# A change to a kernel

A Trainium2 kernel in raw Bass. Each change is traced through the code before it is run; then its result is given, and at the end why.

## The inputs

From the reference program:

~~~python
kernel_name = 'mk_gps_d2_gnn_r16_2d9c27'
~~~

The reference program's inputs, by name, type and shape:

~~~text
x: float32 [625, 1024]
src: int32 [20625]
dst: int32 [20625]
edge_type_8: int32 [20625]
L0_gnn_weight: float32 [8, 1024, 1024]
L0_gnn_root: float32 [1024, 1024]
L0_gnn_bias: float32 [1024]
L0_gnn_w_gate: float32 [2048, 1024]
L0_gnn_b_gate: float32 [1024]
L0_mix_W_qkv: float32 [3072, 1024]
L0_mix_b_qkv: float32 [3072]
L0_mix_W_proj: float32 [1024, 1024]
L0_mix_b_proj: float32 [1024]
L0_mix_proj_mat: float32 [64, 64]
L0_ffn_ln_g: float32 [1024]
L0_ffn_ln_b: float32 [1024]
L0_ffn_w1: float32 [256, 1024]
L0_ffn_w2: float32 [1024, 256]
L1_gnn_W: float32 [1024, 1024]
L1_gnn_b: float32 [1024]
L1_mix_Wq: float32 [1024, 1024]
L1_mix_bq: float32 [1024]
L1_mix_Wk: float32 [1024, 1024]
L1_mix_bk: float32 [1024]
L1_mix_Wv: float32 [1024, 1024]
L1_mix_bv: float32 [1024]
L1_mix_Wo: float32 [1024, 1024]
L1_mix_bo: float32 [1024]
L1_mix_P: float32 [64, 64]
L1_ffn_Wg_s: float32 [128, 1024]
L1_ffn_Wu_s: float32 [128, 1024]
L1_ffn_Wd_s: float32 [1024, 128]
L1_ffn_Wg: float32 [8, 128, 1024]
L1_ffn_Wu: float32 [8, 128, 1024]
L1_ffn_Wd: float32 [8, 1024, 128]
L1_ffn_Wr: float32 [8, 1024]
L1_ffn_rb: float32 [8]
~~~

## The kernel

This version passes the check below. Parts that the changes do not touch are left out, as marked.

~~~python
import itertools
import numpy as np
import concourse.bass as bass
from concourse import mybir
from concourse.alu_op_type import AluOpType as ALU
F32 = mybir.dt.float32
F32R = mybir.dt.float32r
F16 = mybir.dt.float16
BF16 = mybir.dt.bfloat16
I32 = mybir.dt.int32
I16 = mybir.dt.int16
U16 = mybir.dt.uint16
ACT = mybir.ActivationFunctionType
AX = mybir.AxisListType
NODES, D = 625, 1024
P, T = 125, 5
KT = D // 128
# ... lines 18 to 27 left out
NP2 = 626
C1, C2 = 500, 125
H0, H1 = 313, 312
# ... lines 31 to 34 left out
G_PRE1 = 8
# ... lines 36 to 38 left out
NST = 4
NSL = 8
B_PRE0, B_PROJ0, B_PRE1, B_PROJ1, NBIAS = 0, 10, 12, 20, 22
def build(nc, a, out):
    PE, DVE, ALE, POOL, SP = nc.tensor, nc.vector, nc.scalar, nc.gpsimd, nc.sync
    sems = {}
    def S(name):
        if name not in sems:
            sems[name] = nc.alloc_semaphore(name)
        return sems[name]
# ... lines 49 to 54 left out
    def at(name, shape, dt, offset):
        return nc.alloc_sbuf_tensor_at(name, shape, dt, offset=offset)
    R_STREAM = region(NST * 2048 + 2 * NSL * 2048)
    R_XT = region(2 * KT * NP2 * 4)
    R_A = region(50176)
    R_XN = region(2 * T * D * 2)
    R_NAT = region(T * D * 4)
    R_RING = region(T * 2048)
    R_EXTRA = region(20480)
    R_CONST = region(6144)
    R_SMALL = region(2560)
    R_KV = region(1184)
    w_stage = at("w_stage", [128, NST, 512], F32, R_STREAM)
    w_hi = at("w_hi", [128, NSL, 512], F32R, R_STREAM + NST * 2048)
    w_lo = at("w_lo", [128, NSL, 512], F32R, R_STREAM + NST * 2048 + NSL * 2048)
    xt_hi = at("xt_hi", [128, KT, NP2], F32R, R_XT)
    xt_lo = at("xt_lo", [128, KT, NP2], F32R, R_XT + KT * NP2 * 4)
# ... lines 72 to 75 left out
    ps = nc.alloc_psum_tensor("ps", [128, 8, 512], F32)
# ... lines 77 to 83 left out
    ident = const("ident", [128, 128], F32)
# ... lines 85 to 89 left out
    zero = const("zero", [128, 1], F32)
# ... lines 91 to 95 left out
    def small(name, shape, dt):
        o = spl[0]
        n = int(np.prod(shape[1:])) * mybir.dt.size(dt)
        spl[0] += n + (-n) % 32
        assert spl[0] <= R_SMALL + 2560, name
        return at(name, shape, dt, o)
# ... lines 102 to 111 left out
    rgam = small("rgam", [128, 2], F32)
    qcur = small("qcur", [128, 1], I32)
    qcand = small("qcand", [128, 1], I32)
    q_rank, q_cand, q_took, q_top, q_part = (
        small(n, [128, 1], F32) for n in ("q_rank", "q_cand", "q_took", "q_top", "q_part"))
    qs = small("qs", [128, 1], F32)
    p_iota = small("p_iota", [128, 1], F32)
# ... lines 119 to 124 stand in the diff
    def meet():
        phase_no[0] += 1
        for n, e in lanes.items():
            e.drain().then_inc(S("ph_" + n), 1)
        for n, e in lanes.items():
            for o in lanes:
# ... lines 131 to 139 left out
    def dma(dst, src, name, eng=None):
        (eng or ALE).dma_start(dst, src).then_inc(S(name), 16)
        return (name, nxt(name, 16))
    def dma_after(mark, dst, src, name):
        ALE.wait_ge(S(mark[0]), mark[1])
        return dma(dst, src, name)
    def wait(eng, *marks):
        for name, v in marks:
            eng.wait_ge(S(name), v)
    stream = a["stream"]
    def load_chunk(c, q, shift=0):
# ... lines 151 to 156 stand in the diff
                load_chunk(i * NSL + q, q, shift)
# ... lines 158 to 164 stand in the diff
    bd = at("a0_bd", [128, 128], F32, R_KV + 544)
    for m in range(3):
        load_x(SP, m)
    for c in range(NST):
        load_chunk(c, c)
    for c in range(NST, NSL):
        load_chunk(c, c)
    for nm, dst in (("src", ed_src), ("dst", ed_dst), ("typ", ed_typ)):
        SP.dma_start(dst[:], a[nm].rearrange("(p c) -> p c", c=EC)).then_inc(S("ld_edges"), 16)
    SP.wait_ge(S("bd_zero"), 1)
    for i in range(2):
        SP.dma_start(bd[64 * i:64 * i + 64, 64 * i:64 * i + 64], a["pm0"]).then_inc(S("ld_bd"), 16)
# ... lines 177 to 190 left out
    POOL.sem_inc(S("split_done"), NST)
# ... lines 192 to 194 left out
    def split_chunk(c, q, turn):
        POOL.wait_ge(S(f"landed{q % NST}"), 16 * turn)
        POOL.wait_ge(S("w_used"), c + 1)
# ... lines 198 to 200 left out
        POOL.tensor_tensor(w_lo[:, q, :], w_stage[:, q % NST, :], w_hi[:, q, :].bitcast(F32),
                           ALU.subtract).then_inc(S("split_done"), 1)
# ... lines 203 to 208 left out
    def split_low(c, q):
        POOL.wait_ge(S("hi_done"), c + 1)
        POOL.tensor_tensor(w_lo[:, q, :], w_stage[:, q % NST, :], w_hi[:, q, :].bitcast(F32),
                           ALU.subtract).then_inc(S("split_done"), 1)
    for c in range(NSL):
        split_low(c, c)
    for g in range(G_PRE0 - 1):
        for m in range(T):
            POOL.wait_ge(S("bank_free"), (g + 1) * T + m + 1)
            POOL.dma_start(pre[g, m], ring[:, m, :]).then_inc(S(f"stpre0_{m}"), 16)
    POOL.wait_ge(S("split_done"), NST + C_BACK)
# ... lines 220 to 224 left out
    for g in range(2):
        POOL.dma_start(z[:, :, g * 512:(g + 1) * 512], pre[2 + g].rearrange("t p f -> p t f")).then_inc(S("ld_z"), 16)
    for c in range(C_PROJ + KT, C_L1):
        split_low(c, c % NSL)
    POOL.wait_ge(S("split_done"), NST + C_L1 + NSL)
# ... lines 230 to 232 left out
    def split_act(c):
        ALE.wait_ge(S(f"landed{c % NST}"), 16 * (c // NST + 1))
        ALE.wait_ge(S("w_used"), c + 1)
        ALE.activation(w_hi[:, c % NSL, :], w_stage[:, c % NST, :], ACT.Copy).then_inc(S("hi_done"), 1)
    def split_dve(c):
        DVE.wait_ge(S("hi_done"), c + 1)
        DVE.tensor_tensor(w_lo[:, c % NSL, :], w_stage[:, c % NST, :], w_hi[:, c % NSL, :].bitcast(F32),
                          ALU.subtract).then_inc(S("split_done"), 1)
    PE.sem_inc(S("w_used"), NSL)
    DVE.wait_ge(S("consts"), 1)
    DVE.tensor_copy(iota16[:], iota_i[:])
    DVE.tensor_scalar(iota1_16[:], iota_i[:], 1.0, None, ALU.add)
    DVE.tensor_copy(p_iota[:], p_iota_i[:])
# ... lines 246 to 251 stand in the diff
        for h in halves_:
            DVE.bn_stats(stats[:, m, h, :], src[:, m, h * 512:(h + 1) * 512])
    def ln_tile(src, dst, m):
        return DVE.tensor_scalar(dst[:, m, :], src[:, m, :], mv[:, m, 0:1], rs[:, m:m + 1], ALU.subtract, ALU.mult)
    def newton_rsqrt():
        DVE.reciprocal(rs[:], t5[:])
# ... lines 258 to 269 left out
    def transpose_split(src, width, nk, hi, lo):
        free = []
        for k in range(nk):
# ... lines 273 to 275 left out
            for m in range(T):
                dst = ps[0:width, b, m * P:(m + 1) * P] if m < 4 else ps[0:width, b + 1, 0:P]
# ... lines 278 to 281 left out
            mk = sig(ALE.activation(hi[0:width, k, C1:NODES], ps[0:width, b + 1, 0:C2], ACT.Copy), "tr_hi")
            wait(DVE, mk)
            DVE.tensor_tensor(lo[0:width, k, 0:C1], ps[0:width, b, 0:C1],
                              hi[0:width, k, 0:C1].bitcast(F32), ALU.subtract)
            free.append(sig(DVE.tensor_tensor(lo[0:width, k, C1:NODES], ps[0:width, b + 1, 0:C2],
                                              hi[0:width, k, C1:NODES].bitcast(F32), ALU.subtract), "tr_lo"))
    def three(dst, l_hi, l_lo, r_hi, r_lo, first, last):
# ... lines 289 to 302 stand in the diff
                    last.then_inc(S("w_used"), 1)
                elif k == KT - 1:
                    last.then_inc(S("bank_full"), 1)
                if between:
                    between(k, m)
    def dense_pe_rows(g, c0, g0):
        for m in range(T):
            PE.wait_ge(S("bank_free"), (g + g0) * T + m + 1)
            for k in range(KT):
                if m == 0:
                    PE.wait_ge(S("split_done"), NST + c0 + g * KT + k + 1)
                last = three(ps[0:P, m, :], xt_hi[:, k, m * P:(m + 1) * P], xt_lo[:, k, m * P:(m + 1) * P],
                             w_hi[:, k, :], w_lo[:, k, :], k == 0, k == KT - 1)
                if m == T - 1:
# ... lines 317 to 322 stand in the diff
            for m in rows:
                if k == 0:
                    PE.wait_ge(S("bank_free"), g0 * T + m + 1)
                last = three(ps[0:P, m, :], xt_hi[:, k, m * P:(m + 1) * P], xt_lo[:, k, m * P:(m + 1) * P],
                             w_hi[:, k, :], w_lo[:, k, :], k == 0, k == KT - 1)
                if m == T - 1:
                    last.then_inc(S("w_used"), 1)
                elif k == KT - 1:
                    last.then_inc(S("bank_full"), 1)
            behind(k)
    def wait_bank(eng, g, m, c0, g0):
        if m < T - 1:
            eng.wait_ge(S("bank_full"), (g + g0) * (T - 1) + m + 1)
        else:
            eng.wait_ge(S("w_used"), NSL + c0 + (g + 1) * KT)
    def dense_to_pre(groups, bias0, side):
        c0, g0 = done["chunks"], done["groups"]
        tag = f"pre{g0}"
        bias_t = at("bias_" + tag, [P, 512], F32, R_EXTRA)
        def load_bias(g):
            ALE.wait_ge(S("bank_free"), (g + g0) * T + T)
            ALE.dma_start(bias_t[:], a["bias"][bass.ds(g + bias0, 1), :].to_broadcast([P, 512])).then_inc(S("b" + tag), 16)
# ... lines 345 to 347 left out
        def evacuate(g):
            DVE.wait_ge(S("b" + tag), 16 * g + 16)
            for m in range(T):
                wait_bank(DVE, g, m, c0, g0)
                if g:
                    DVE.wait_ge(S(f"st{tag}_{m}"), 16 * g)
                DVE.tensor_tensor(ring[:, m, :], ps[0:P, m, :], bias_t[:], ALU.add).then_inc(S("bank_free"), 1)
        side(lambda g, between=None: dense_pe(g, c0, g0, between=between), evacuate, load_bias)
# ... lines 356 to 358 left out
    kv = at("a0_kv", [128, 130], F32, R_KV)
# ... lines 360 to 374 left out
    def newton_row(m):
        r, t, v_ = rs[:, m:m + 1], t5[:, m:m + 1], va[:, m:m + 1]
# ... lines 377 to 450 left out
    for rows in ((0, 1), (2, 3, 4)):
        if rows[0]:
            PE.wait_ge(S("x_low"), T)
        for k in range(KT):
            PE.wait_ge(S("split_done"), NST + k + 1)
            for m in rows:
                if k == 0:
                    PE.wait_ge(S("bank_free"), m + 1)
                last = three(ps[0:P, m, :], xt_hi[:, k, m * P:(m + 1) * P], xt_lo[:, k, m * P:(m + 1) * P],
# ... lines 460 to 665 left out
    def hist_pe_rest(g, gm):
        PE.wait_ge(S("hi_rest"), g + 2)
        for j in range(2):
            q = 2 * gm + j
            PE.matmul(group_banks(gm)[1], hot_row[q][:, 0:P], hot_col[q][:, C1:NB], start=(j == 0), stop=(j == 1),
                      skip_group_check=True).then_inc(S("hi_pe"), 1)
    def hist_pe(g, gm):
        hist_pe_rest(g - 1, (gm - 1) % 4)
        for j in range(2):
# ... lines 675 to 678 left out
            PE.matmul(group_banks(gm)[0], hot_row[q][:, 0:P], hot_col[q][:, 0:C1], start=(j == 0), stop=(j == 1),
                      skip_group_check=True)
    def beside(dense, evacuate, load_bias):
# ... lines 682 to 715 left out
        def scatter_step(i):
            def between(k, m):
                for j in range(sc_per):
                    if j * T // sc_per == m:
                        scatter_pe((i * KT + k) * sc_per + j, j)
# ... lines 721 to 766 left out
        def hist_step(h):
            def between(k, m):
                n = hist_of(h, k * T + m)
                if n is not None:
                    hist_pe(h * per + n, (h * per + n) % 4)
# ... lines 772 to 804 left out
    def last_evacuate(m):
        g = G_PRE0 - 1
        DVE.wait_ge(S("st_last"), 16)
        wait_bank(DVE, g, m, 0, 0)
        DVE.tensor_tensor(last_pre[:, m, :], last_pre[:, m, :], ps[0:P, m, :], ALU.add).then_inc(S("bank_free"), 1)
    mtmp = [at(f"mtmp{i}", [128, H0], F32, R_EXTRA + i * 1280) for i in range(4)]
# ... lines 811 to 817 stand in the diff
    mx = at("a0_mx", [P, 2, 2 * T], F32, R_EARLY + 2624)
    den = at("a0_den", [P, T, 2], F32, R_EARLY + 2720)
    eps_t = at("a0_eps", [P, 1], F32, R_EARLY + 2784)
    qft = qt[:, 0, :]
    ao = at("ao", [P, T, D], F32, R_A)
    x1 = at("x1", [P, T, D], F32, R_A + T * D * 4)
# ... lines 824 to 832 left out
    def load_head(eng, h, first=False):
        for i, dst in enumerate((qkf[:, 0], qkf[:, 1], vx[:, :, 0:128])):
# ... lines 835 to 839 left out
            eng.dma_start(dst, part).then_inc(S("a0_ld"), 16)
    SP.wait_ge(S("a_hi"), 1)
    for m in range(T):
        SP.wait_ge(S(f"stpre0_{m}"), 16 * (G_PRE0 - 2) + 16)
    load_head(SP, 0, first=True)
    for m in range(T):
        SP.wait_ge(S("bank_free"), G_PRE0 * T + m + 1)
        SP.dma_start(pre[G_PRE0 - 1, m], last_pre[:, m, :]).then_inc(S("st_last"), 16)
    SP.wait_ge(S("st_last"), 16 + 16 * T)
    for g in range(2):
        SP.dma_start(nat[:, :, g * 512:(g + 1) * 512], pre[g].rearrange("t p f -> p t f")).then_inc(S(f"ld_u{g}"), 16)
# ... lines 851 to 853 left out
    def sp_late(c):
        if c == C_PROJ - 4:
            SP.wait_ge(S("a0_st"), 16 * (REL - 1))
            SP.wait_ge(S("c_sum"), REL)
            SP.dma_start(ao[:, :, 0:7 * 128], ao_dram[:, :, 0:7 * 128]).then_inc(S("ld_ao"), 16)
        if C_PROJ - 3 <= c < C_PROJ + 2:
            m = c - (C_PROJ - 3)
            SP.dma_start(x1[:, m, :], a["x"][m * P:(m + 1) * P, :]).then_inc(S("ld_res"), 16)
        if c == C_PROJ + 2:
            SP.wait_ge(S("mt_ready"), 1 + 16 * REL)
            SP.dma_start(w1[:], a["w1t"]).then_inc(S("ld_w"), 16)
# ... lines 865 to 893 left out
    c0, g0 = done["chunks"], done["groups"]
    many = PE.value_load(flag_i[0:1, 0:1], min_val=0, max_val=1)
    def feed_pe(src, k, n):
        if n >= 2:
            PE.wait_ge(S("feed_lo"), n - 1)
        for m in range(T):
            dst = ps[:, 5 + n % 2, m * P:(m + 1) * P] if m < 4 else ps[:, 7, 128 * (n % 2):128 * (n % 2) + P]
# ... lines 901 to 915 left out
    def counts_pe(r):
        PE.wait_ge(S("a_hi"), r + 1)
        for i in range(2):
            bank, h0, hn = ag_bank(i)
# ... lines 920 to 929 left out
    def att_pe_a(r):
        PE.wait_ge(S("a0_ld"), r * 48 + 48)
        PE.wait_ge(S("ag_free"), r * 18 + 21)
        for i in range(2):
            for m in range(T):
                dst = ps[:, 5 + i, m * P:(m + 1) * P] if m < 4 else ps[:, 7, 128 * i:128 * i + P]
                t_ = PE.transpose(dst, qkf[:, i, m, :], ident[0:P, 0:P])
        t_.then_inc(S("a0_A"), 1)
    def att_pe_b(r):
        PE.wait_ge(S("a0_Ad"), r + 1)
        PE.wait_ge(S("a0_Aa"), r + 1)
        for i in range(2):
            for m in range(T):
                dst = ps[0:P, 5 + i, m * 128:(m + 1) * 128] if m < 4 else ps[0:P, 7, i * 128:(i + 1) * 128]
                t_ = PE.matmul(dst, qt[:, i, m * P:(m + 1) * P], bd[:], start=True, stop=True)
        t_.then_inc(S("a0_B"), 1)
    def att_pe_c(r):
        PE.wait_ge(S("a0_E"), r + 1)
        for m in range(T):
            dst = ps[:, 5, m * P:(m + 1) * P] if m < 4 else ps[:, 6, 0:P]
            PE.transpose(dst, qkf[:, 0, m, :], ident[0:P, 0:P])
        for m in range(T):
            t_ = PE.matmul(ps[:, 6, 128:258], qkf[:, 1, m, :], vx[:, m, :], start=(m == 0), stop=(m == T - 1),
                           skip_group_check=True)
# ... lines 954 to 963 left out
    def relation_pe(r, more):
        PE.wait_ge(S("a0_Dd"), r + 1)
        for i in range(2, 18):
            bank, h0, hn = ag_bank(i)
            PE.wait_ge(S("ag_free"), r * 18 + i + 1)
            k = i // 2 - 1
            dst = ps[:, bank, 0:hn]
# ... lines 971 to 1006 left out
    def relation_act(r):
        for i in range(2, 18):
            h0, hn = halves[i % 2]
# ... lines 1010 to 1016 left out
        ALE.activation(fview, fview, ACT.Exp, scale=att_scale, bias=eps_t[:]).then_inc(S("a0_E"), 1)
# ... lines 1018 to 1020 left out
    def norm_again(m):
        ALE.activation(xn32[:, m, :], x1[:, m, :], ACT.Identity, scale=r_first[:, m:m + 1], bias=m_first[:, m:m + 1])
        ALE.activation(x1[:, m, :], x1[:, m, :], ACT.Identity, scale=r_first1[:, m:m + 1],
                       bias=m_first[:, m:m + 1]).then_inc(S("x_again"), 1)
# ... lines 1025 to 1042 left out
    def counts_dve(r):
        for i in range(2):
            bank, h0, hn = ag_bank(i)
# ... lines 1046 to 1073 left out
    def att_dve_back(r, heads):
        DVE.wait_ge(S("a0_D"), r + 1)
        parts = ((7, 0, 3), (5, 3, 2))
        for bk, m0, n in parts:
            v_ = ps[0:P, bk, 0:130 * n].rearrange("p (t f) -> p t f", f=130)
# ... lines 1079 to 1082 left out
        for bk, m0, n in parts:
            v_ = ps[0:P, bk, 0:130 * n].rearrange("p (t f) -> p t f", f=130)
# ... lines 1085 to 1088 left out
    def relation_dve(r, more, early=None):
        DVE.wait_ge(S("rcnt"), r + 1)
        def low(j):
            h0, hn = halves[j % 2]
# ... lines 1093 to 1095 left out
        for j in range(16):
            i = j + 2
            bank, h0, hn = ag_bank(i)
# ... lines 1099 to 1132 left out
                DVE.tensor_tensor(u_, u_, ps[0:P, m, :], ALU.add).then_inc(S("bank_free"), 1)
# ... lines 1134 to 1145 left out
    c0, g0 = done["chunks"], done["groups"]
# ... lines 1147 to 1164 left out
    MAGIC = 1.5 * 2.0 ** 23
# ... lines 1166 to 1171 left out
        ALE.activation(wf, wf, ACT.Copy, scale=rgam[:, i:i + 1], bias=MAGIC).then_inc(S("w_round"), 1)
    for i, (w, wq) in enumerate(((w1, w1q), (w2, w2q))):
        ALE.wait_ge(S("w_clip"), i + 1)
        ALE.activation(wq[:].rearrange("p k f -> p (k f)"), w[:].rearrange("p k f -> p (k f)"), ACT.Copy,
                       bias=-MAGIC).then_inc(S("wq_done"), 1)
# ... lines 1177 to 1200 left out
        DVE.tensor_tensor(o, o, ps[0:P, m, :], ALU.add).then_inc(S("bank_free"), 1)
# ... lines 1202 to 1235 left out
        DVE.tensor_tensor(z[:, m, c], nat[:, m, c], ps[0:P, m, :], ALU.mult).then_inc(S("bank_free"), 1)
# ... lines 1237 to 1262 left out
        r, t, v_ = rs[:, m:m + 1], t5[:, m:m + 1], va[:, m:m + 1]
# ... lines 1264 to 1310 left out
    def find_rank(h, width, rank, beside=None):
# ... lines 1312 to 1319 left out
        parts = lambda dt: cand[width][:].bitcast(dt).rearrange("p (n two) -> p n two", two=2)
# ... lines 1321 to 1360 left out
        last = ck_hi[:].rearrange("p (s e) -> p s e", e=8)[:, :, 7]
# ... lines 1362 to 1588 left out
    def tile_norm(m, o):
# ... lines 1590 to 1593 left out
        ln_tile(x1, nat, m).then_inc(S("x_norm"), 1)
# ... lines 1595 to 1626 left out
    ct_hi = at("ct_hi", [P, T, NP2], F32R, R_EXTRA + 2048)
    ct_lo = [at(f"ct_lo{k}", [P, NP2], F32R, R_A + 2 * T * D * 4 + k * 2560 if k < 3 else R_EXTRA + 2048 + 12544 + (k - 3) * 2528)
             for k in range(T)]
    c_nat = at("c_nat", [P, T, NODES], F32, R_NAT)
    h_nat = [at(f"h_nat{h}", [P, T, 512], F32, R_XN + h * 10240) for h in range(2)]
    hp_lo = [at(f"hp_lo{h}", [P, T, 512], F32R, R_XN + h * 10240) for h in range(2)]
    hp_hi = [at(f"hp_hi{h}", [P, T, 512], F32R, R_NAT + h * 10240) for h in range(2)]
# ... lines 1634 to 1662 stand in the diff
    QK_BEFORE = (270, 272, 283, 288, 296, 301, 306, 311)
    V_BEFORE = (276, 279, 284, 289, 300, 302, 307, 312)
# ... lines 1665 to 1689 stand in the diff
    for m in range(T):
        ALE.sem_inc(S(f"stl1_{m}"), 16)
    def load_bias1(g):
        ALE.wait_ge(S("bank_free"), (g + g0) * T + T)
# ... lines 1694 to 1699 stand in the diff
    down_var(1)
    tile_norm(0, AGAIN)
    tile_norm(1, AGAIN)
    tile_high(0, AGAIN)
    tile_high(1, AGAIN)
# ... lines 1705 to 1718 left out
    tile_norm(4, AGAIN)
    tile_high(4, AGAIN)
    tile_low(4, AGAIN)
    ALE.dma_start(bias_o[:], a["bias"][B_PROJ1:B_PROJ1 + 2, :].rearrange("(o g) f -> o g f", o=1).to_broadcast(
        [P, 2, 512])).then_inc(S("ld_bo"), 16)
# ... lines 1724 to 1775 stand in the diff
        for t in range(T):
# ... lines 1777 to 1788 stand in the diff
        if m == 0:
            PE.wait_ge(S("hp_ready"), h + 1)
        PE.wait_ge(S("bank_free"), (h + G_AGG) * T + m + 1)
        for k in range(T):
            c = slice(m * P, (m + 1) * P)
            t_ = three(ps[0:P, m, :], ct_hi[:, k, c], ct_lo[k][:, c], hp_hi[h][:, k, :], hp_lo[h][:, k, :], k == 0, k == T - 1)
        t_.then_inc(S("bank_full" if m < T - 1 else "agg1_last"), 1)
# ... lines 1796 to 1806 left out
            if rows[0] == 2 and k == 1:
                tile_turn(4, AGAIN)
        return behind
    for rows in ((0, 1), (2, 3), (4,)):
        PE.wait_ge(S("x_low"), AGAIN + rows[-1] + 1)
# ... lines 1812 to 1818 stand in the diff
        if n >= 6:
            if n == 6:
                PE.wait_ge(S("a1_Dd"), HEADS2)
            feed_pe(ao1, n - 6, FEED1 + n - 6)
    dense_pe(0, C_P1, G_P1, lambda k: PE.wait_ge(S("feed_lo"), FEED1 + k + 1), beside_proj1)
    def beside_last(k):
        if k in (3, 5):
# ... lines 1826 to 1865 stand in the diff
                DVE.wait_ge(S(f"stl1_{m}"), 16 * g + 16)
                o = ring[:, m, :]
# ... lines 1868 to 1873 stand in the diff
                                      ALU.mult, ALU.subtract)
# ... lines 1875 to 1909 stand in the diff
            DVE.drain()
            DVE.reciprocal(den[:], den[:])
            DVE.drain()
            for bk, m0, n in parts:
                v_ = ps[0:P, bk, 0:130 * n].rearrange("p (t f) -> p t f", f=130)
# ... lines 1915 to 1918 left out
    def agg1_dve(n):
        h, m = n // T, n % T
        if m < T - 1:
            DVE.wait_ge(S("bank_full"), (h + G_AGG) * (T - 1) + m + 1)
        else:
            DVE.wait_ge(S("agg1_last"), h + 1)
        o = x1[:, m, h * 512:(h + 1) * 512]
        DVE.scalar_tensor_tensor(o, ps[0:P, m, :], dis[:, m:m + 1], o, ALU.mult, ALU.add).then_inc(S("bank_free"), 1)
    DVE.tensor_copy(c_nat[:], relation_counts(REL - 1).rearrange("p (t x) -> p t x", x=NB)[:, :, 0:NODES])
    DVE.drain()
    for t in range(T):
# ... lines 1930 to 1962 stand in the diff
                hp_dve(0, m)
        if S_AGG < s <= S_AGG + 3:
            for m in range(2 * (s - S_AGG) - 2, min(2 * (s - S_AGG), T)):
                hp_dve(1, m)
        if s >= S_AGG + 6:
            feed_dve(s - S_AGG - 6, FEED1 + s - S_AGG - 6)
# ... lines 1969 to 1972 left out
    def proj1_evac(g, m):
        wait_bank(DVE, g, m, C_P1, G_P1)
        o = x1[:, m, g * 512:(g + 1) * 512]
        DVE.tensor_tensor(o, o, ps[0:P, m, :], ALU.add).then_inc(S("bank_free"), 1)
# ... lines 1977 to 1995 left out
    mk = dma(wr[:], a["wrt"], "ld_wr")
    mk = dma(rb[:], a["rb"].to_broadcast([P, NEXP]), "ld_wr")
    for m in range(T):
        proj1_evac(0, m)
    wait(DVE, mk)
# ... lines 2001 to 2008 stand in the diff
        for k in range(KT):
            t_ = three(ps[0:NEXP, bank, 0:hn], wr_hi[:, k, :], wr_lo[:, k, :], xt_hi[:, k, h0:h0 + hn], xt_lo[:, k, h0:h0 + hn],
                       k == 0, k == KT - 1)
        t_.then_inc(S("router"), 1)
    def router_copy(i):
        h0, hn, bank = H_ROUTER[i]
        DVE.wait_ge(S("router"), i + 1)
        DVE.tensor_copy(lgt[:, h0:h0 + hn], ps[0:NEXP, bank, 0:hn]).then_inc(S("logits"), 1)
# ... lines 2017 to 2040 left out
    c0, g0 = done["chunks"], done["groups"]
# ... lines 2042 to 2135 left out
    c0, g0 = done["chunks"], done["groups"]
# ... lines 2137 to 2173 left out
                DVE.sem_inc(S("bank_free"), 1)
    for eng in (ALE, SP):
        eng.wait_ge(S("st_out"), 16 * n_part[0])
def kernel(**inputs):
# ... lines 2178 to 2189 left out
    stream = np.concatenate(
# ... lines 2191 to 2195 left out
    bias = np.concatenate([v[n] for n in ("L0_gnn_bias", "L0_gnn_b_gate", "L0_mix_b_qkv", "L0_mix_b_proj", "L1_gnn_b",
# ... lines 2197 to 2213 left out
~~~

## The check

Each version is built for the chip and then run in the instruction-level simulator with its race detector on. The run must end, and the outputs must be finite and agree with the reference within bounds. A version can fail by a data race, a semaphore race, a deadlock, NaN or inf, wrong values, a read of memory that it has not written, or a refusal by the build. The simulator fills memory that was never written with NaN and refuses most reads of bytes that still belong to an earlier tile. The race detector takes semaphore waits and drains, with what follows from them, as order. Queue order serves between TensorE's matmuls and transposes, except in the row-tile case below; on another engine it does not order a compute instruction's write after an earlier compute instruction's read, whatever the distance. It also counts as data races, when nothing orders them, two engines on one PSUM bank and 32-partition quadrant, reads included; two matmuls from different row tiles of one tiling mode into one bank and quadrant; and two Pool instructions in which different Q7 cores both read or both write the same 16 partitions, the cores being counted from each operand's start partition. A wait on an engine's compute instruction covers its earlier compute instructions. Most reads of SBUF or PSUM bytes last written under another tensor's name are refused, padding included.

## Change 1, to the kernel above

~~~diff
--- before.py
+++ after.py
@@ -119,6 +119,7 @@
     p_iota_i = small("p_iota_i", [128, 1], I32)
     qrs = small("qrs", [128, 1], F32)
     pre = nc.dram_tensor("pre", [G_PRE0, T, P, 512], F32, kind="Internal").ap()
+    pre_t = nc.dram_tensor("pre_t", [4, 4, 128, NODES], F32, kind="Internal").ap()
     ao_dram = nc.dram_tensor("ao_dram", [P, T, D], F32, kind="Internal").ap()
     lanes = {"pe": PE, "dve": DVE, "act": ALE}
     phase_no = [0]
@@ -151,6 +152,12 @@
         SP.wait_ge(S("split_done"), c + 1)
         SP.dma_start(w_stage[:, q % NST, :],
                      stream[bass.ds(c + shift, 1)].rearrange("a p f -> p (a f)")).then_inc(S(f"landed{q % NST}"), 16)
+    def load_block(c, q, base, s):
+        b = s // 2
+        SP.wait_ge(S("split_done"), c + 1)
+        SP.dma_start(w_stage[:, q % NST, :].rearrange("p (k f) -> p k f", k=4),
+                     stream[base + 4 * (s % 2):base + 4 * (s % 2) + 4, :, b * 128:(b + 1) * 128].rearrange(
+                         "k p f -> p k f")).then_inc(S(f"landed{q % NST}"), 16)
     def load_rounds(first, last, shift=0):
         with SP.Fori(first // NSL, last // NSL) as i:
             for q in range(NSL):
@@ -158,7 +165,8 @@
     nloop = NSTREAM // NSL
     AHEAD = NST + NSL - 2
     C_REL, C_PROJ, C_GATE, C_L1 = 80, 208, 224, 240
-    L1_ORDER = (2, 4, 6, 3, 5, 7, 0, 1)
+    L1_ORDER = (6, 2, 4, 3, 5, 7, 0, 1)
+    TURNED1 = (1, 2, 3, 4)
     def load_x(eng, m):
         eng.dma_start(nat[:, m, :], a["x"][m * P:(m + 1) * P, :]).then_inc(S(f"ld_x{m}"), 16)
     ed_src, ed_dst, ed_typ = (at(n, [P, EC], I32, R_A + 50176 - (i + 1) * 672) for i, n in enumerate(("ed_src", "ed_dst", "ed_typ")))
@@ -246,6 +254,8 @@
     DVE.tensor_copy(ident16[:], ident[:])
     DVE.memset(ones16[:], 1.0)
     DVE.memset(ones_b[:], 1.0)
+    for n in (xt_hi, xt_lo):
+        DVE.tensor_copy(n[:, :, NODES:NP2], zero[:].unsqueeze(1).to_broadcast([128, KT, 1]))
     done = {"chunks": 0, "groups": 0}
     DVE.sem_inc(S("bank_free"), T)
     def stats_tile(src, m, halves_=(0, 1)):
@@ -289,14 +299,14 @@
         PE.matmul(dst, l_hi, r_hi, start=first, stop=False)
         PE.matmul(dst, l_hi, r_lo, start=False, stop=False)
         return PE.matmul(dst, l_lo, r_hi, start=False, stop=last)
-    def dense_pe(g, c0, g0, extra_wait=None, between=None):
+    def dense_pe(g, c0, g0, extra_wait=None, between=None, freed=(1, 2, 3, 4, 5)):
         for k in range(KT):
             if extra_wait:
                 extra_wait(k)
             PE.wait_ge(S("split_done"), NST + c0 + g * KT + k + 1)
             for m in range(T):
                 if k == 0:
-                    PE.wait_ge(S("bank_free"), (g + g0) * T + m + 1)
+                    PE.wait_ge(S("bank_free"), (g + g0) * T + freed[m])
                 last = three(ps[0:P, m, :], xt_hi[:, k, m * P:(m + 1) * P], xt_lo[:, k, m * P:(m + 1) * P],
                              w_hi[:, k, :], w_lo[:, k, :], k == 0, k == KT - 1)
                 if m == T - 1:
@@ -317,6 +327,26 @@
                     last.then_inc(S("w_used"), 1)
                 elif k == KT - 1:
                     last.then_inc(S("bank_full"), 1)
+    halves = ((0, H0), (H0, H1))
+    EVEN = ((0, 314), (314, 312))
+    def dense_turned(g, c0, g0, turned_before, between):
+        for s in range(KT):
+            b = s // 2
+            PE.wait_ge(S("split_done"), NST + c0 + g * KT + s + 1)
+            if s % 2 == 0:
+                PE.wait_ge(S("bank_free"), (g + g0) * T + (5 if turned_before else 4) if b == 1 else
+                           (g + g0) * T + (3 if turned_before else 2) if b == 0 else (g + g0 + 1) * T + b - 1)
+            for kk in range(4):
+                k = 4 * (s % 2) + kk
+                f = slice(kk * 128, kk * 128 + 128)
+                for h, (h0, hn) in enumerate(EVEN):
+                    last = three(ps[:, 2 * (b % 2) + h, 0:hn], w_hi[:, s, f], w_lo[:, s, f], xt_hi[:, k, h0:h0 + hn],
+                                 xt_lo[:, k, h0:h0 + hn], k == 0, k == KT - 1)
+                    if kk == 3 and h == 1:
+                        last.then_inc(S("w_used"), 1)
+                    elif k == KT - 1:
+                        last.then_inc(S("bank_full"), 1)
+            between(s)
     def dense_part(c0, g0, rows, behind):
         for k in range(KT):
             PE.wait_ge(S("split_done"), NST + c0 + k + 1)
@@ -811,7 +841,6 @@
     a_hi = at("a_hi", [P, T, NB], F16, R_EXTRA + 5120)
     a_lo = at("a_lo", [P, T, NB], F16, R_EXTRA + 5120 + 6272)
     rcnt = at("rcnt", [128, NP2], F32, R_EXTRA + 5120 + 2 * 6272)
-    halves = ((0, H0), (H0, H1))
     qkf = at("a0_qkf", [P, 2, T, 128], F32, R_RING)
     qt = at("a0_qt", [128, 2, NODES], F32, R_RING + 5120)
     vx = at("a0_vx", [P, T, 130], F32, R_EARLY)
@@ -1634,29 +1663,35 @@
     ao1 = at("ao1", [P, T, D], F32, R_A)
     bias_l1 = at("bias_l1", [P, 512], F32, R_EXTRA)
     bias_o = at("bias_o", [P, 2, 512], F32, R_NAT + 12544)
-    qk_even = at("a1_qk0", [P, 2, T, 128], F32, R_XN)
-    qk_odd = at("a1_qk1", [P, 2, T, 128], F32, R_XN + 5120)
-    qk_late_even = at("a1_qk2", [P, 2, T, 128], F32, R_NAT + 10240)
-    qk_late_odd = at("a1_qk3", [P, 2, T, 128], F32, R_RING)
+    ring_t = at("ring_t", [128, 4, 628], F32, R_RING)
+    qt_even = at("a1_qt0", [128, 2, NP2], F32, R_XN)
+    qt_odd = at("a1_qt1", [128, 2, NP2], F32, R_XN + 5120)
+    kf_early = at("a1_kf0", [P, T, 128], F32, R_XN + 10240)
+    qf_early = at("a1_qf0", [128, NP2], F32, R_XN + 12800)
+    vx_even = at("a1_vx0", [P, T, 130], F32, R_XN + 15328)
+    qt_late_even = at("a1_qt2", [128, 2, NP2], F32, R_NAT + 10240)
+    vx_late_even = at("a1_vx2", [P, T, 130], F32, R_NAT + 15360)
+    qt_late_odd = at("a1_qt3", [128, 2, NP2], F32, R_RING)
+    kf_late = at("a1_kf1", [P, T, 128], F32, R_RING + 5024)
+    qf_late = at("a1_qf1", [128, NP2], F32, R_RING + 7616)
     vx_odd = vx
-    vx_even = at("a1_vx0", [P, T, 130], F32, R_XN + 15296)
-    vx_late_even = at("a1_vx2", [P, T, 130], F32, R_NAT + 15360)
-    qt_early = at("a1_qt0", [128, 2, NODES], F32, R_XN + 10240)
-    qt_late = at("a1_qt1", [128, 2, NODES], F32, R_RING + 5120)
+    bias_t = small("bias_t", [128, 4, 4], F32)
     HALF = HEADS2 // 2
-    def qk_of(h):
-        return (qk_late_odd if h % 2 else qk_late_even) if h >= HALF else qk_odd if h % 2 else qk_even
+    a1_scale = 64.0 ** -0.25
+    def qt_of(h):
+        return (qt_late_odd if h % 2 else qt_late_even) if h >= HALF else qt_odd if h % 2 else qt_even
     def vx_of(h):
         return vx_odd if h % 2 else vx_late_even if h >= HALF else vx_even
-    def qt_of(h):
-        return qt_late if h >= HALF else qt_early
+    def kf_of(h):
+        return kf_late if h >= HALF else kf_early
+    def qf_of(h):
+        return qf_late if h >= HALF else qf_early
     c0, g0 = done["chunks"], done["groups"]
     assert c0 == C_L1
     G_AGG, G_P1 = g0 + G_PRE1, g0 + G_PRE1 + 2
     C_P1 = c0 + G_PRE1 * KT
     S_AGG = G_PRE1 * KT
     FEED1 = 2 * KT
-    A_STEP = (28, 33, 37, 42, 52, 57, 61, 66)
     B_STEP = (29, 34, 38, 43, 53, 58, 62, 67)
     C_STEP = (30, 35, 39, 44, 54, 59, 63, 68)
     D_STEP = (31, 36, 41, 45, 55, 60, 65, 69)
@@ -1665,25 +1700,32 @@
     def stored1(n):
         for m in range(T):
             SP.wait_ge(S(f"stl1_{m}"), 16 * n + 16)
-    def head_part(which, h):
-        return pre[2 + 2 * which + h // HALF, :, :, (h % HALF) * 128:(h % HALF + 1) * 128].rearrange("t p f -> p t f")
     def load_qk(h):
-        stored1(2 if h < HALF else 5 if h == HALF else 6)
+        if h <= HALF:
+            for m in ((h % HALF,) if h % HALF < 3 else (3, 4)):
+                SP.wait_ge(S(f"stl1_{m}"), 16 * (3 if h < HALF else 5) + 16)
+        else:
+            stored1(6)
+        if h >= 2:
+            SP.wait_ge(S("a1_B"), h - 1)
+        for i in range(2):
+            SP.dma_start(qt_of(h)[:, i, 0:NODES], pre_t[2 * i + h // HALF, h % HALF]).then_inc(S(f"a1_qk{h % 2}"), 16)
+    def load_v(h):
+        stored1(1 if h < HALF else 6)
         if h >= 2:
             SP.wait_ge(S("a1_C"), h - 1)
-        for i in range(2):
-            SP.dma_start(qk_of(h)[:, i], head_part(i, h)).then_inc(S(f"a1_qk{h % 2}"), 16)
-    def load_v(h):
-        stored1(3 if h < HALF else 6)
-        if h >= 2:
-            SP.wait_ge(S("a1_C"), h - 1)
-        SP.dma_start(vx_of(h)[:, :, 0:128], head_part(2, h)).then_inc(S(f"a1_v{h % 2}"), 16)
+        SP.dma_start(vx_of(h)[:, :, 0:128], pre[6 + h // HALF, :, :, (h % HALF) * 128:(h % HALF + 1) * 128].rearrange(
+            "t p f -> p t f")).then_inc(S(f"a1_v{h % 2}"), 16)
     for c in range(C_L1 + NSL, C_P1 + 2 * NSL):
         if c in QK_BEFORE:
             load_qk(QK_BEFORE.index(c))
         if c in V_BEFORE:
             load_v(V_BEFORE.index(c))
-        load_chunk(c, c % NSL, (L1_ORDER[(c - C_L1) // KT] - (c - C_L1) // KT) * KT if c < C_P1 else 0)
+        g, s = (c - C_L1) // KT, (c - C_L1) % KT
+        if g in TURNED1:
+            load_block(c, c % NSL, C_L1 + L1_ORDER[g] * KT, s)
+        else:
+            load_chunk(c, c % NSL, (L1_ORDER[g] - g) * KT if c < C_P1 else 0)
     load_rounds(C_P1 + 2 * NSL, nloop * NSL)
     for c in range(nloop * NSL, NSTREAM):
         load_chunk(c, c % NSL)
@@ -1694,6 +1736,10 @@
         r = B_PRE1 + L1_ORDER[g]
         ALE.dma_start(bias_l1[:], a["bias"][r:r + 1, :].to_broadcast([P, 512])).then_inc(S("ld_bl1"), 16)
     load_bias1(0)
+    for i in range(4):
+        r = B_PRE1 + 2 + i
+        ALE.dma_start(bias_t[:, i, :], a["bias"][r, :].rearrange("(b f) -> f b", f=128),
+                      allow_slow_non_contiguous=True).then_inc(S("ld_bt"), 16)
     down_add(0)
     down_var(0)
     down_add(1)
@@ -1724,52 +1770,37 @@
     ALE.dma_start(bd[0:64, 0:64], a["pm1"]).then_inc(S("ld_bd1"), 16)
     ALE.dma_start(bd[64:128, 64:128], a["pm1"]).then_inc(S("ld_bd1"), 16)
     def att1_pe(s):
-        if s in A_STEP:
-            h = A_STEP.index(s)
-            qk = qk_of(h)
+        if s in B_STEP:
+            h = B_STEP.index(s)
+            qt = qt_of(h)
             PE.wait_ge(S(f"a1_qk{h % 2}"), h // 2 * 32 + 32)
             if h == HALF:
                 for m in range(T):
                     PE.wait_ge(S(f"stl1_{m}"), 16 * 6 + 16)
             if h == 0:
                 PE.wait_ge(S("ct_done"), 1 + T)
+                PE.wait_ge(S("ld_bd1"), 32)
             else:
                 PE.wait_ge(S("a1_Dd"), h)
-            for i in range(2):
-                for m in range(T):
-                    dst = ps[:, 5 + i, m * P:(m + 1) * P] if m < 4 else ps[:, 7, 128 * i:128 * i + P]
-                    t_ = PE.transpose(dst, qk[:, i, m, :], ident[0:P, 0:P])
-            t_.then_inc(S("a1_A"), 1)
-        if s in B_STEP:
-            h = B_STEP.index(s)
-            PE.wait_ge(S("a1_Ad"), h + 1)
-            PE.wait_ge(S("a1_Aa"), h + 1)
-            if h == 0:
-                PE.wait_ge(S("ld_bd1"), 32)
-            for i in range(2):
-                for m in range(T):
-                    dst = ps[0:P, 5 + i, m * 128:(m + 1) * 128] if m < 4 else ps[0:P, 7, i * 128:(i + 1) * 128]
-                    t_ = PE.matmul(dst, qt_of(h)[:, i, m * P:(m + 1) * P], bd[:], start=True, stop=True)
+            for m in range(T):
+                dst = ps[0:P, 5, m * 128:(m + 1) * 128] if m < 4 else ps[0:P, 7, 384:512]
+                PE.matmul(dst, qt[:, 1, m * P:(m + 1) * P], bd[:], start=True, stop=True)
+            for i, (h0, hn) in enumerate(halves):
+                t_ = PE.matmul(ps[:, 6 + i, 0:hn], bd[:], qt[:, 0, h0:h0 + hn], start=True, stop=True, skip_group_check=True)
             t_.then_inc(S("a1_B"), 1)
         if s in C_STEP:
             h = C_STEP.index(s)
-            qk = qk_of(h)
             PE.wait_ge(S("a1_E"), h + 1)
             PE.wait_ge(S(f"a1_v{h % 2}"), h // 2 * 16 + 16)
             for m in range(T):
-                dst = ps[:, 5, m * P:(m + 1) * P] if m < 4 else ps[:, 6, 0:P]
-                PE.transpose(dst, qk[:, 0, m, :], ident[0:P, 0:P])
-            for m in range(T):
-                t_ = PE.matmul(ps[:, 6, 128:258], qk[:, 1, m, :], vx_of(h)[:, m, :], start=(m == 0), stop=(m == T - 1),
-                               skip_group_check=True)
+                t_ = PE.matmul(ps[:, 5, 0:130], kf_of(h)[:, m, :], vx_of(h)[:, m, :], start=(m == 0), stop=(m == T - 1))
             t_.then_inc(S("a1_C"), 1)
         if s in D_STEP:
             h = D_STEP.index(s)
-            PE.wait_ge(S("a1_Ca"), h + 1)
             PE.wait_ge(S("a1_Cd"), h + 1)
             for m in range(T):
-                t_ = PE.matmul(ps[0:P, 7 if m < 3 else 5, 130 * (m % 3):130 * (m % 3) + 130],
-                               qt_of(h)[:, 0, m * P:(m + 1) * P], kv[:], start=True, stop=True)
+                t_ = PE.matmul(ps[0:P, 7 if m < 3 else 6, 130 * (m % 3):130 * (m % 3) + 130],
+                               qf_of(h)[:, m * P:(m + 1) * P], kv[:], start=True, stop=True)
             t_.then_inc(S("a1_D"), 1)
     def ct_pe(k):
         PE.wait_ge(S("ct_done"), k + 1)
@@ -1777,12 +1808,14 @@
             dst = ps[0:P, 5, t * P:(t + 1) * P] if t < 4 else ps[0:P, 6, 0:P]
             t_ = PE.transpose(dst, c_nat[:, t, k * P:(k + 1) * P], ident[0:P, 0:P])
         t_.then_inc(S("ct_full"), 1)
+    def beside_step(g, s):
+        if g == 1 and s < T:
+            ct_pe(s)
+        att1_pe(g * KT + s)
     def beside_pre1(g):
         def between(k, m):
             if m == T - 1:
-                if g == 1 and k < T:
-                    ct_pe(k)
-                att1_pe(g * KT + k)
+                beside_step(g, k)
         return between
     def agg1_pe(n):
         h, m = n // T, n % T
@@ -1812,7 +1845,10 @@
         PE.wait_ge(S("down_free"), 6 if rows[0] == 0 else 2 * T)
         dense_part(c0, g0, rows, beside_again(rows))
     for g in range(1, G_PRE1):
-        dense_pe(g, c0, g0, between=beside_pre1(g))
+        if g in TURNED1:
+            dense_turned(g, c0, g0, g - 1 in TURNED1, lambda s: beside_step(g, s))
+        else:
+            dense_pe(g, c0, g0, between=beside_pre1(g), freed=(3, 3, 4, 5, 5) if g - 1 in TURNED1 else (1, 2, 3, 4, 5))
     for n in range(2 * T):
         agg1_pe(n)
         att1_pe(S_AGG + n)
@@ -1826,40 +1862,41 @@
             tile_turn(k // 4, LAST)
     dense_part(C_P1 + KT, G_P1 + 1, (0, 1), lambda k: None)
     dense_part(C_P1 + KT, G_P1 + 1, (2, 3, 4), beside_last)
-    a1_scale = 64.0 ** -0.25
-    def att1_act(s):
-        if s in A_STEP:
-            h = A_STEP.index(s)
-            ALE.wait_ge(S("a1_A"), h + 1)
-            ALE.activation(qt_of(h)[:, 1, 0:C1], ps[:, 6, 0:C1], ACT.Copy, scale=a1_scale).then_inc(S("a1_Aa"), 1)
-        if s in C_STEP:
-            h = C_STEP.index(s)
-            ALE.wait_ge(S("a1_C"), h + 1)
-            ALE.activation(qt_of(h)[:, 0, 0:C1], ps[:, 5, 0:C1], ACT.Copy).then_inc(S("a1_Ca"), 1)
     def store1(g):
         for m in range(T):
             ALE.wait_ge(S("bank_free"), (g + g0 + 1) * T + m + 1)
             ALE.dma_start(pre[L1_ORDER[g], m], ring[:, m, :]).then_inc(S(f"stl1_{m}"), 16)
+    def pieces_of(b):
+        return ((b, slice(0, NODES)),) if b < 3 else ((3, slice(0, 314)), (4, slice(314, NODES)))
+    def store_turned(g, b):
+        for m, c in pieces_of(b):
+            ALE.wait_ge(S("bank_free"), (g + g0 + 1) * T + m + 1)
+            ALE.dma_start(pre_t[L1_ORDER[g] - 2, b][:, c], ring_t[:, b, c]).then_inc(S(f"stl1_{m}"), 16)
     def hp_act(h):
         if h == 1:
             ALE.wait_ge(S("a1_C"), HEADS2 - 1)
         for m in range(T):
             ALE.wait_ge(S("bank_free"), (6 + h + g0 + 1) * T + m + 1)
             ALE.activation(hp_hi[h][:, m, :], h_nat[h][:, m, :], ACT.Copy, scale=dis[:, m:m + 1]).then_inc(S("hp_hi"), 1)
-    for s in range(S_AGG + 2 * T):
-        if s and s % KT == 0 and s <= S_AGG:
-            g = s // KT
-            if g <= 6:
+    for s in range(0, S_AGG + 1):
+        g = s // KT
+        if s and s % KT == 0:
+            if g <= 6 and g - 1 not in TURNED1:
                 store1(g - 1)
-            if g < G_PRE1:
+            if g < G_PRE1 and g not in TURNED1:
                 load_bias1(g)
             if g >= 7:
                 hp_act(g - 7)
-        att1_act(s)
+        if g in TURNED1 and s % 2:
+            store_turned(g, s % KT // 2)
     for k in range(KT):
         feed_act(k, FEED1 + k)
+    NATURAL1 = [g for g in range(G_PRE1) if g not in TURNED1]
     def evac_pre1(g):
-        DVE.wait_ge(S("ld_bl1"), 16 * g + 16)
+        DVE.wait_ge(S("ld_bl1"), 16 * NATURAL1.index(g) + 16)
+        if g - 1 in TURNED1:
+            for m in range(T):
+                DVE.wait_ge(S(f"stl1_{m}"), 16 * g + 16)
         for m in range(T):
             wait_bank(DVE, g, m, c0, g0)
             if g < 6:
@@ -1868,6 +1905,21 @@
             else:
                 o = h_nat[g - 6][:, m, :]
             DVE.tensor_tensor(o, ps[0:P, m, :], bias_l1[:], ALU.add).then_inc(S("bank_free"), 1)
+    def evac_turned(g, b):
+        if (g, b) == (1, 0):
+            DVE.wait_ge(S("ld_bt"), 64)
+        if g - 1 not in TURNED1:
+            for m in (b, b + 1):
+                DVE.wait_ge(S(f"stl1_{m}"), 16 * g + 16)
+        DVE.wait_ge(S("w_used"), NSL + c0 + g * KT + 2 * b + 2)
+        bias = bias_t[:, L1_ORDER[g] - 2, b:b + 1]
+        for m, c in pieces_of(b):
+            DVE.wait_ge(S(f"stl1_{m}"), 16 * g + 16)
+            if b < 3:
+                o, v_ = ring_t[:, b, :].rearrange("p (h n) -> p h n", h=2), ps[:, 2 * (b % 2):2 * (b % 2) + 2, 0:314]
+            else:
+                o, v_ = ring_t[:, b, c], ps[:, m - 1, 0:c.stop - c.start]
+            DVE.tensor_scalar(o, v_, bias, a1_scale, ALU.add, ALU.mult).then_inc(S("bank_free"), 1)
     def hp_dve(h, m):
         DVE.wait_ge(S("hp_hi"), h * T + m + 1)
         t_ = DVE.scalar_tensor_tensor(hp_lo[h][:, m, :], h_nat[h][:, m, :], dis[:, m:m + 1], hp_hi[h][:, m, :].bitcast(F32),
@@ -1875,35 +1927,27 @@
         if m == T - 1:
             t_.then_inc(S("hp_ready"), 1)
     def att1_dve(s):
-        if s in A_STEP:
-            h = A_STEP.index(s)
-            qt = qt_of(h)
-            DVE.wait_ge(S("a1_A"), h + 1)
-            DVE.tensor_scalar(qt[:, 0, 0:C1], ps[:, 5, 0:C1], a1_scale, None, ALU.mult)
-            DVE.tensor_scalar(qt[:, :, C1:NODES], ps[:, 7, 0:256].rearrange("p (i n) -> p i n", i=2)[:, :, 0:P],
-                              a1_scale, None, ALU.mult).then_inc(S("a1_Ad"), 1)
         if s in B_STEP:
             h = B_STEP.index(s)
-            qk = qk_of(h)
             DVE.wait_ge(S("a1_B"), h + 1)
-            for i in range(2):
-                DVE.tensor_scalar(qk[:, i, 0:4, :], ps[0:P, 5 + i, :].rearrange("p (t f) -> p t f", t=4), 0.0, 1e-6,
-                                  ALU.max, ALU.add)
-            DVE.tensor_scalar(qk[:, :, 4, :], ps[0:P, 7, 0:256].rearrange("p (i f) -> p i f", i=2), 0.0, 1e-6,
-                              ALU.max, ALU.add).then_inc(S("a1_E"), 1)
+            kf, qf = kf_of(h), qf_of(h)
+            DVE.tensor_scalar(kf[:, 0:4, :], ps[0:P, 5, :].rearrange("p (t f) -> p t f", t=4), 0.0, 1e-6, ALU.max, ALU.add)
+            DVE.tensor_scalar(kf[:, 4, :], ps[0:P, 7, 384:512], 0.0, 1e-6, ALU.max, ALU.add)
+            for i, (h0, hn) in enumerate(halves):
+                t_ = DVE.tensor_scalar(qf[:, h0:h0 + hn], ps[:, 6 + i, 0:hn], 0.0, 1e-6, ALU.max, ALU.add)
+            t_.then_inc(S("a1_E"), 1)
         if s in C_STEP:
             h = C_STEP.index(s)
             DVE.wait_ge(S("a1_C"), h + 1)
-            DVE.tensor_copy(qt_of(h)[:, 0, C1:NODES], ps[:, 6, 0:P])
             for i in range(2):
                 r = slice(64 * i, 64 * i + 64)
-                DVE.tensor_copy(kv[r, 64 * i:64 * i + 64], ps[r, 6, 128 + 64 * i:192 + 64 * i])
-                DVE.tensor_copy(kv[r, 128 + i:129 + i], ps[r, 6, 256:257])
+                DVE.tensor_copy(kv[r, 64 * i:64 * i + 64], ps[r, 5, 64 * i:64 * i + 64])
+                DVE.tensor_copy(kv[r, 128 + i:129 + i], ps[r, 5, 128:129])
             DVE.drain().then_inc(S("a1_Cd"), 1)
         if s in D_STEP:
             h = D_STEP.index(s)
             DVE.wait_ge(S("a1_D"), h + 1)
-            parts = ((7, 0, 3), (5, 3, 2))
+            parts = ((7, 0, 3), (6, 3, 2))
             for bk, m0, n in parts:
                 v_ = ps[0:P, bk, 0:130 * n].rearrange("p (t f) -> p t f", f=130)
                 DVE.tensor_scalar(den[:, m0:m0 + n, :], v_[:, :, 128:130], 1e-6, None, ALU.add)
@@ -1930,33 +1974,38 @@
         b = c_nat[:, t, t * P:(t + 1) * P]
         DVE.tensor_tensor(b, b, ident[0:P, 0:P], ALU.add)
     DVE.drain().then_inc(S("ct_done"), 1)
-    def ct_dve():
-        for k in range(T):
-            DVE.wait_ge(S("ct_full"), k + 1)
-            parts = ((ps[0:P, 5, 0:C1], slice(0, C1)), (ps[0:P, 6, 0:C2], slice(C1, NODES)))
-            for src, c in parts:
-                DVE.tensor_copy(ct_hi[:, k, c], src)
-            DVE.drain()
-            for src, c in parts:
-                t_ = DVE.tensor_tensor(ct_lo[k][:, c], src, ct_hi[:, k, c].bitcast(F32), ALU.subtract)
-            t_.then_inc(S("ct_done"), 1)
+    def ct_dve(k):
+        DVE.wait_ge(S("ct_full"), k + 1)
+        parts = ((ps[0:P, 5, 0:C1], slice(0, C1)), (ps[0:P, 6, 0:C2], slice(C1, NODES)))
+        for src, c in parts:
+            DVE.tensor_copy(ct_hi[:, k, c], src)
+        DVE.drain()
+        for src, c in parts:
+            t_ = DVE.tensor_tensor(ct_lo[k][:, c], src, ct_hi[:, k, c].bitcast(F32), ALU.subtract)
+        t_.then_inc(S("ct_done"), 1)
+    def add_bias_o(g):
         DVE.wait_ge(S("ld_bo"), 16)
-        for g in range(2):
-            o = x1[:, :, g * 512:(g + 1) * 512]
-            DVE.tensor_tensor(o, o, bias_o[:, g, :].unsqueeze(1).to_broadcast([P, T, 512]), ALU.add)
-        DVE.drain()
-        for v_ in (vx_even, vx_late_even):
-            DVE.memset(v_[:, :, 128:130], 1.0)
+        o = x1[:, :, g * 512:(g + 1) * 512]
+        DVE.tensor_tensor(o, o, bias_o[:, g, :].unsqueeze(1).to_broadcast([P, T, 512]), ALU.add)
         DVE.drain()
     for s in range(S_AGG + 2 * T):
-        if s and s % KT == 0 and s <= S_AGG:
-            evac_pre1(s // KT - 1)
-            if s == KT:
-                ct_dve()
+        g = s // KT
+        if s and s % KT == 0 and s <= S_AGG and g - 1 not in TURNED1:
+            evac_pre1(g - 1)
             att1_dve(s - 1)
         if s >= S_AGG:
             agg1_dve(s - S_AGG)
-        if s % KT < KT - 1 or s >= S_AGG:
+        if g in TURNED1 and s % 2:
+            evac_turned(g, s % KT // 2)
+        if KT <= s < KT + T:
+            ct_dve(s - KT)
+        if s in (KT + 5, KT + 6):
+            add_bias_o(s - KT - 5)
+        if s == KT + 7:
+            for v_ in (vx_even, vx_late_even):
+                DVE.memset(v_[:, :, 128:130], 1.0)
+            DVE.drain()
+        if s % KT < KT - 1 or g in TURNED1 or s >= S_AGG:
             att1_dve(s)
         if s == 59:
             for m in range(T):
@@ -2001,8 +2050,6 @@
     DVE.tensor_copy(wr_hi[:], wr[:])
     DVE.drain()
     DVE.tensor_tensor(wr_lo[:], wr[:], wr_hi[:].bitcast(F32), ALU.subtract)
-    for n in (xt_hi, xt_lo):
-        DVE.tensor_copy(n[:, :, NODES:NP2], zero[:].unsqueeze(1).to_broadcast([128, KT, 1]))
     H_ROUTER = ((0, 314, 4), (314, 312, 7))
     def router_pe(i):
         h0, hn, bank = H_ROUTER[i]
~~~

### Trace

1. The hunks, in order.
 - DRAM tensor `pre_t` [4,4,128,625]; `load_block` fills `w_stage` with four 128x128 blocks.
 - `L1_ORDER` becomes (6,2,4,3,5,7,0,1), with `TURNED1` (1,2,3,4).
 - The zeroing of column 625 of `xt_hi`/`xt_lo` moves to the start.
 - `dense_pe` gains `freed`; new `dense_turned` uses banks 0-3.
 - New `ring_t`, `qt_*`, `kf_*`, `qf_*` and `bias_t`. `load_qk`/`load_v` get new waits, and `ld_bt` is new.
 - The A step is gone. B, C and D use banks 5, 6, 7. `store_turned` and `evac_turned` use `stl1_m` and `bank_free`.
 - `ct_dve`, `add_bias_o` and the ones memset are spread over steps 8 to 15.

2. Are the right weights in the right slot? Group 1, s=0 is c=248, slot 0. The source is `stream[base:base+4, :, 0:128]` with base 240+16=256. s=1 takes rows base+4..base+7. PE reads `w_hi[:, s, f]` with k=4*(s%2)+kk, and c%8 equals s because 240 divides by 8. The trn2 array computes lhsT.T @ rhs, so the output is 128 features by nodes. Chunks 240..247 are loaded in left-out lines; whether they follow `L1_ORDER[0]` is not printed.

3. Do the PE counters still add up? Per step one `w_used` fires (kk=3, h=1). k=7 with h=0 fires `bank_full` once per block, four per group, equal to T-1. `evac_turned` waits for NSL+c0+8g+2b+2, the second step of block b. `bank_free` gets 1+1+1+2=5. All totals match the natural groups.

4. Can PE overwrite a bank that is still being read?
 - Group 1, b=0 needs +2 (tiles 0,1) and b=1 needs +4 (tiles 2,3). b=2 needs the next base +1 (block 0 evacuated) and b=3 needs +2.
 - Group 2, b=0 needs +3, the old block 2 in banks 0,1; b=1 needs +5, both pieces of block 3.
 - Group 5 is natural with (3,3,4,5,5): bank 2 after piece 3, bank 3 after piece 4. Bank 4 was last used in group 0.
 No bank is shared with a reader, which the Trainium skill's PSUM page demands by bank and quadrant.

5. Ring aliasing: `ring_t` row b covers bytes 2512b..2512b+2511, against natural tiles of 2048. Row 0 meets tiles 0,1; row 1 tiles 1,2; row 2 tiles 2,3; row 3 tiles 3,4. `for m in (b, b+1)` waits for exactly those at 32, which is preset 16 plus group 0. Later groups wait `stl1_b` at 16g+16. Group 5 waits all five at 96 before reusing the natural layout. Row end 10048 fits 10240.

6. Are the stores and loads paired? Groups 1,2,3,4 go to `pre_t` 0,2,1,3. `load_qk(0)` waits `stl1_0` at 64, groups 0 to 2, and reads indices 0 and 2, block 0. Head 3 waits `stl1_3` and `stl1_4`. Head 4 waits 96 on `stl1_0`, groups to 4. Heads 5 to 7 wait 112. V half 0 is group 0, `stored1(1)`=32; half 1 is group 5, `stored1(6)`=112.

7. Does SP stall PE for ever? Head 2's B comes at step 38, chunk 278, and its load before c=283. Loading c=282 needs split_done 283, chunk 278 split, which needs chunk 270 used. That holds before PE stops. Head 5: load at 301 needs group 5 stored, which depends on PE only through step 47. Head 7 at 311 waits a1_B 6, step 58. DVE at 9 waits steps 8 and 9 plus ct_full, all ahead of PE's need at step 12. No cycle.

8. Attention algebra: formerly q'=qT.T@bd and then a transpose; now `matmul(..., bd, qt[:,0])` gives bd.T@qT directly, the same matrix. K stays natural in bank 5 plus bank 7 columns 384:512, disjoint from 0:312. (x+bias)*a1_scale repeats bias then scale. C writes bank 5 after a1_E, and D writes banks 7 and 6 after a1_Cd. The next B waits a1_Dd.

9. Memory under the new names: `qt_even` 0..5008, `qt_odd` to 10128, `kf_early` to 12800, `qf_early` to 15304, `vx_even` 15328..17928, inside 20480. `h_nat[0]` is written at step 56, after early head 3 ends at 45. `qt_late_even` overlies `c_nat` and `bias_o`; its load waits a1_B 3, long after `add_bias_o` and ct. `hp_hi[1]` waits a1_C 7, head 6 past B and C. `kf_late` follows PE's wait on 112.

10. DVE neighbours: `add_bias_o` ends with a drain before the memset on overlapping bytes. `ct_dve` keeps its drain between `ct_hi` and `ct_lo`. The second write of a `ring_t` row is ordered after the first through bank_free, the DMA and stl1.

11. `bias_t`: four DMAs to 64, waited for once before group 1. Rows B_PRE1+2+i match index L1_ORDER-2. A per-partition scalar with an immediate is legal for VectorE. `small` grows by 64 bytes; its total is not printed.

12. ACT: NATURAL1 is [0,5,6,7], so `ld_bl1` targets are 16, 32, 48, 64, matching four loads. `load_bias1(5)` waits for group 4 fully evacuated, and `store_turned(4,3)` precedes it on the queue.

13. Is every byte read by `evac_turned` written? For b<3, `ps[:, pair, 0:314]` takes columns 312:314 of bank 1 or 3, while the second half writes only 312. Partitions 0..124 hold older natural sums. Partitions 125..127 there depend on earlier full-height writes in left-out lines. The result lands in `ring_t` columns 626,627, never stored. The printed lines do not settle it; it stays open as a possible unwritten read.

14. Column 625 is written early, and PE reads it in groups 1 to 4 and again in the router. Printed lines place no other tensor in R_XT; left-out ones might. Its product falls in ring column 625, outside `0:NODES`, but the name rule would matter.

15. Weighing: counters, banks, aliases and algebra close. The riskiest new access is the 314-wide PSUM read of step 13, with column 625 of `xt_hi` next. The second rests on the early `DVE.tensor_copy(n[:, :, NODES:NP2], ...)`. No printed line makes either fail, so a pass is forecast, with an unwritten or foreign read as the main alternative.

Verdict before the run: it passes the check (chance of passing: 71 in 100).

### Result

The version read memory that it had not written, or went out of bounds.

~~~text
RuntimeError: Attempt to read data for psum tensor ps (id: 1) accessed memory that's partially uninitialized
~~~

## Trying a fix

Step 13 found it as an open risk: the uninitialized `ps` read is likely `evac_turned`'s 314-wide pair, whose second bank is written 312 wide. The message prints no bank or column; left-out writes decide partitions 125..127. Each half needs its own width; `EVEN` can stay.

~~~diff
--- before.py
+++ after.py
@@ -1917,5 +1917,6 @@
             DVE.wait_ge(S(f"stl1_{m}"), 16 * g + 16)
             if b < 3:
-                o, v_ = ring_t[:, b, :].rearrange("p (h n) -> p h n", h=2), ps[:, 2 * (b % 2):2 * (b % 2) + 2, 0:314]
+                DVE.tensor_scalar(ring_t[:, b, 0:314], ps[:, 2 * (b % 2), 0:314], bias, a1_scale, ALU.add, ALU.mult)
+                o, v_ = ring_t[:, b, 314:NODES], ps[:, 2 * (b % 2) + 1, 0:NODES - 314]
             else:
                 o, v_ = ring_t[:, b, c], ps[:, m - 1, 0:c.stop - c.start]
~~~

Blocks 0 to 2 now read 314 columns of the first bank and 311 of the second, all written by the block's own matmuls on 128 partitions. Together they fill `ring_t` columns 0:625, exactly what `store_turned` reads. `bank_free` still rises once, on the second instruction, which covers the first, so every count stays. The halves write disjoint columns. The main risk is a later fault that this early stop hid, since most of layer 1 had not yet run. Chance of passing: 83 in 100.

The patched version passed the check.

The pass confirms the unequal widths as the fault, and the patch cures it: each half reads only what its own matmuls wrote; it was not run on a chip. One VectorE instruction more per block for `b < 3` is the price; the `b == 3` pieces already had exact widths. "most of layer 1 had not yet run" is inferred from the likely first read, not shown by the message.

## Why change 1 failed

The rule is the check's: every PSUM element read must have been written, padding included. Before the change, the ring evacuation read `ps[0:P, m, :]`, exactly what the natural matmuls write.

A chip would not be harmed: VectorE works per partition, and the stray values land in `ring_t` columns 626 and 627, while stores end at `NODES` = 625.

The trace in hindsight. Step 13 reached the right access, then ended "it stays open", and step 15 turned that into a pass with "No printed line makes either fail". That relied on an earlier full-height write that nothing printed shows. The bounds were enough to lean the other way: 314 read against 312 written, `ps[:, ...]` against `ps[0:P, ...]`, under a check that counts padding.

That the result is never stored, also in step 13, bears on the chip only, not on a check of the read itself.

Step 14's second candidate, column 625 of `xt_hi`, is no fault here: the patched version keeps the early zeroing and the 312-column matmuls that read it. Recounted, the banks of step 4, the `stl1` values of steps 5 and 6 and the byte ranges of step 9 hold.

To carry over. When an evacuation reads PSUM, above all when it spans two banks filled with unequal widths, compare its columns and partitions with what has been written to each bank by then; padding that is never stored must still be written before the simulator allows the read.
